# A change to a kernel

A Trainium2 kernel in raw Bass. Each change is traced through the code before it is run; then its result is given, and at the end why.

## The inputs

The reference program's inputs, by name, type and shape:

~~~text
x: float32 [16, 128, 256]
ctx_1024: float32 [16, 128, 256]
L0_attn_rkv_w: float32 [1536, 256]
L0_attn_out_w: float32 [256, 512]
L0_attn_time_decay: float32 [256]
L0_attn_time_first: float32 [256]
L0_attn_time_decay_rev: float32 [256]
L0_attn_time_first_rev: float32 [256]
L0_xattn_Wq: float32 [256, 256]
L0_xattn_bq: float32 [256]
L0_xattn_Wk: float32 [256, 256]
L0_xattn_bk: float32 [256]
L0_xattn_Wv: float32 [256, 256]
L0_xattn_bv: float32 [256]
L0_xattn_Wo: float32 [256, 256]
L0_xattn_bo: float32 [256]
L0_ffn_w_q: float32 [1024, 256]
L0_ffn_w_k: float32 [256, 256]
L0_ffn_w_v: float32 [256, 256]
L0_ffn_w_o: float32 [256, 1024]
L0_ffn_g1: float32 [256]
L0_ffn_g2: float32 [256]
L0_ffn_w_gate: float32 [8, 256]
L0_ffn_w1: float32 [8, 896, 256]
L0_ffn_w3: float32 [8, 896, 256]
L0_ffn_w2: float32 [8, 256, 896]
~~~

## The kernel

This version passes the check below. Parts that the changes do not touch are left out, as marked.

~~~python
from contextlib import ExitStack
import numpy as np
import concourse.bass as bass
from concourse import mybir
F32 = mybir.dt.float32
I32 = mybir.dt.int32
ALU = mybir.AluOpType
ACT = mybir.ActivationFunctionType
AX = mybir.AxisListType
P = 128
B, S, D = 16, 128, 256
TOK = B * S
DC = D // P
GROUPS, GB = 4, 4
GT = GB * S
UNITS = 4
# ... lines 17 to 22 left out
LEVELS = 15.0
TILES = 14
JOBS = 27
# ... lines 26 to 28 left out
MAGIC = 12582912.0
# ... lines 30 to 34 left out
class Steps:
    def __init__(self, eng, sem):
        self.eng, self.sem, self.start, self.base, self.at = eng, sem, 0, 0, 0
    def did(self, ins):
        ins.then_inc(self.sem, 1)
        self.at += 1
    def wait(self):
        self.eng.wait_ge(self.sem, self.base + self.at)
    def turn(self, i, per):
        self.base, self.at = self.start + i * per, 0
    def done(self, turns, per):
        assert self.at == per, f"{self.at} steps a turn, not {per}"
        self.start += turns * per
        self.base, self.at = self.start, 0
def wide(ap, n):
    p, a = ap.shape
    return ap.rearrange("p (a o) -> p a o", o=1).to_broadcast([p, a, n])
def each(ap, n):
    p, w = ap.shape
    return ap.rearrange("p (o w) -> p o w", o=1).to_broadcast([p, n, w])
class Shared:
    def __init__(self, nc, t, out, top):
        self.nc, self.t, self.out, self.top = nc, t, out, top
        self.steps = {}
        def dram(name, shape):
            return nc.dram_tensor(name, shape, F32, kind="Internal").ap()
        self.weights_d = dram("weights_d", (JOBS, P, TILES * P))
        self.mixed_d = dram("mixed_d", (TOK, D))
        self.crossed_d = dram("crossed_d", (TOK, D))
        self.hidden_d = dram("hidden_d", (TOK, D))
        self.normed_d = dram("normed_d", (TOK, D))
        self.sorted_d = dram("sorted_d", (SORTED, D))
        self.expert_d = dram("expert_d", (SORTED, D))
        self.banks = top.enter_context(nc.psum_tensor("banks", [P, 8, 512], F32))
        self.consts = self.buffer(top, "consts", [C_END])
        self.ident = self.consts[:, C_ID:C_ID + P]
        self.magic = self.buffer(top, "magic", [1])
        self.minus_half = self.buffer(top, "minus_half", [4])
        self.logits = self.buffer(top, "logits", [B, E])
        self.zeros = self.buffer(top, "zeros", [D])
        self.places = self.buffer(top, "places", [2, B], I32)
        self.shares = self.buffer(top, "shares", [2, B])
        self.block_expert = self.buffer(top, "block_expert", [BLOCKS], I32)
        self.s_consts = self.semaphore("s_consts")
        self.s_fill = self.semaphore("s_fill")
        self.s_zeroed = self.semaphore("s_zeroed")
        self.s_held = self.semaphore("s_held")
    def semaphore(self, name):
        return self.top.enter_context(self.nc.semaphore(name))
    def buffer(self, stack, name, shape, dt=F32):
        return stack.enter_context(self.nc.sbuf_tensor(name, [P] + shape, dt))
def prep_stage(k):
    nc, t, banks = k.nc, k.t, k.banks
    with ExitStack() as own:
        raw = [k.buffer(own, f"raw{j}", [TILES, P]) for j in range(3)]
        level = [k.buffer(own, f"level{j}", [TILES, P]) for j in range(3)]
        turned = [k.buffer(own, f"turned{j}", [TILES, P]) for j in range(3)]
# ... lines 92 to 192 stand in the diff
    with ExitStack() as own:
        x_turned = [k.buffer(own, f"x_turned{d}", [DC, TOK]) for d in range(2)]
        x_rows = k.buffer(own, "x_rows", [B, D])
        w_rkv = k.buffer(own, "w_rkv", [DC, 6 * D])
        w_out = k.buffer(own, "w_out", [UNITS, D])
        decay = k.buffer(own, "decay", [UNITS])
        first = k.buffer(own, "first", [UNITS])
        step_decay = k.buffer(own, "step_decay", [UNITS])
        top = [k.buffer(own, f"top{p}", [GB, S + 1]) for p in range(2)]
        gap = [k.buffer(own, f"gap{p}", [2, GT]) for p in range(2)]
        weight = [k.buffer(own, f"weight{p}", [4, GT]) for p in range(2)]
        values = [k.buffer(own, f"values{p}", [GT]) for p in range(2)]
        gate = [k.buffer(own, f"gate{p}", [GT]) for p in range(2)]
        new_value = [k.buffer(own, f"new_value{p}", [2, GT]) for p in range(2)]
        carry = [k.buffer(own, f"carry{p}", [2, GT + 1]) for p in range(2)]
        old_part = [k.buffer(own, f"old_part{p}", [2, GT]) for p in range(2)]
        ratio = [k.buffer(own, f"ratio{p}", [2, GT]) for p in range(2)]
        y = k.buffer(own, "y", [UNITS, GB, S])
        summed = k.buffer(own, "summed", [GB, D])
        mixed = k.buffer(own, "mixed", [GB, D])
        ln_stat = k.buffer(own, "ln_stat", [GB, 6])
        ln_mean = k.buffer(own, "ln_mean", [GB, 2])
        ln_eps = k.buffer(own, "ln_eps", [GB])
        ln_scale = k.buffer(own, "ln_scale", [GB])
    mix_loads = k.semaphore("mix_loads")
    decay_ready = k.semaphore("decay_ready")
    rkv_ready = k.semaphore("rkv_ready")
    vr_ready = k.semaphore("vr_ready")
    gaps_ready = k.semaphore("gaps_ready")
    weights_ready = k.semaphore("weights_ready")
    new_ready = k.semaphore("new_ready")
    scans_ready = k.semaphore("scans_ready")
    old_ready = k.semaphore("old_ready")
    unit_done = k.semaphore("unit_done")
    mix_out = k.semaphore("mix_out")
    mix_var = k.semaphore("mix_var")
    mix_scale = k.semaphore("mix_scale")
    mix_normed = k.semaphore("mix_normed")
    k.mix_stored = k.semaphore("mix_stored")
    mix_free = k.semaphore("mix_free")
    LOADS = 7
    FROM_PAST, FROM_NEW, OLD, NOW = range(4)
    def sync(sp):
        for src, dst in ((t["rkv_t"], w_rkv), (t["x_fwd_t"], x_turned[0]), (t["x_bwd_t"], x_turned[1])):
            sp.dma_start(dst[:, :, :], src.rearrange("(c p) n -> p c n", p=P)).then_inc(mix_loads, 16)
        sp.dma_start(decay[:, :], t["decay"]).then_inc(mix_loads, 16)
        sp.dma_start(first[:, :], t["first"]).then_inc(mix_loads, 16)
        sp.dma_start(w_out[:, :, :], t["out_t"].rearrange("(c p) n -> p c n", p=P)).then_inc(mix_loads, 16)
        sp.dma_start(x_rows[:, :, :], t["x"].rearrange("(b p) n -> p b n", p=P)).then_inc(mix_loads, 16)
        sp.sem_inc(mix_free, 1)
        with sp.Fori(0, GROUPS) as g:
            sp.wait_ge(mix_normed, g + 1)
            sp.dma_start(k.mixed_d[bass.ds(g * GT, GT), :].rearrange("(b p) n -> p b n", p=P),
                         mixed[:, :, :]).then_inc(k.mix_stored, 16)
            sp.wait_ge(k.mix_stored, 16 * g + 16)
            sp.sem_inc(mix_free, 1)
    def tensor(pe):
        pe.wait_ge(mix_loads, 16 * LOADS)
        def project(g, u, n, wait=True):
# ... lines 252 to 255 left out
            for m in range(3):
                for kc in range(DC):
                    col = (3 * d + m) * D + c * P
                    last = pe.matmul(banks[:, 3 * (u % 2) + m, :], w_rkv[:, kc, col:col + P],
                                     x_turned[d][:, kc, bass.ds(g * GT, GT)], start=(kc == 0), stop=(kc == DC - 1))
# ... lines 261 to 273 left out
        with pe.Fori(0, GROUPS - 1) as g:
# ... lines 275 to 280 left out
    def scalar(act):
        act.wait_ge(mix_loads, 16 * LOADS)
        act.activation(step_decay[:, :], decay[:, :], ACT.Exp).then_inc(decay_ready, 1)
        with act.Fori(0, GROUPS) as g:
            for u in range(UNITS):
# ... lines 286 to 288 left out
                act.activation(gate[p][:, :], banks[:, 3 * p, :], ACT.Exp, scale=-1.0)
                act.copy(values[p][:, :], banks[:, 3 * p + 2, :]).then_inc(vr_ready, 1)
                act.wait_ge(gaps_ready, n + 1)
                act.activation(weight[p][:, :, :], weight[p][:, :, :], ACT.Exp).then_inc(weights_ready, 1)
    def gpsimd(pool):
        with pool.Fori(0, GROUPS) as g:
# ... lines 295 to 307 left out
    def vector(dve):
        st = k.steps["dve"]
        def gaps(u, n):
# ... lines 311 to 321 left out
            dve.scalar_tensor_tensor(out=past, in0=before, scalar=step_decay[:, u:u + 1], in1=keys,
                                     op0=ALU.add, op1=ALU.subtract)
            st.did(dve.scalar_tensor_tensor(out=now, in0=keys, scalar=first[:, u:u + 1], in1=before,
                                            op0=ALU.add, op1=ALU.subtract))
# ... lines 326 to 338 left out
        def finish(u, n):
# ... lines 340 to 347 left out
            st.did(dve.reciprocal(ratio[p][:, 1, :], old_part[p][:, 1, :]))
# ... lines 349 to 352 left out
        def norm(g):
            for b in range(GB):
                if b % 2 == 0:
                    dve.wait_ge(mix_out, 2 * g + b // 2 + 1)
                last = dve.tensor_tensor(
                    summed[:, b:b + 1, :], banks[:, 6 + b // 2:7 + b // 2, (b % 2) * D:(b % 2 + 1) * D],
                    x_rows[:, bass.ds(GB * g + b, 1), :], ALU.add)
# ... lines 360 to 365 left out
            dve.sem_inc(k.s_held, 1)
# ... lines 367 to 373 left out
            for b in range(GB):
                last = dve.tensor_scalar(mixed[:, b, :], summed[:, b, :], ln_mean[:, b, 0:1], ln_scale[:, b:b + 1],
                                         ALU.subtract, ALU.mult)
# ... lines 377 to 381 left out
        dve.sem_inc(unit_done, 2)
# ... lines 383 to 385 left out
        st.done(1, 3)
        PER = 6 * UNITS + 3
        gaps(0, 0)
        st.done(1, 2)
        with dve.Fori(0, GROUPS - 1) as g:
            st.turn(g, PER)
# ... lines 392 to 397 left out
        st.done(GROUPS - 1, PER)
# ... lines 399 to 405 left out
        st.done(1, PER - 2)
    return sync, tensor, vector, scalar, gpsimd
def norm_stats(k, dve, st, stats, mean, eps, rows):
    st.did(dve.bn_stats(stats, rows))
    st.wait()
    dve.sem_inc(k.s_held, 1)
# ... lines 412 to 414 left out
def cross_stage(k):
    nc, t, banks = k.nc, k.t, k.banks
# ... lines 417 to 462 left out
    TURNS = B // 2
    TURN, QK, V, SCORES, PROBS_T, HEADS = 0, 1, 2, 3, 5, 7
    joined_read = k.semaphore("joined_read")
    def sync(sp):
# ... lines 467 to 471 left out
        for j in range(2):
            sp.sem_inc(k.cross_stored[j], 16)
        def load(j, n):
            sp.dma_start(x_in[j][:, :], k.mixed_d[bass.ds(n * S, S), :]).then_inc(rows_in[j], 16)
            sp.dma_start(ctx_t[j][:, :, :], t["ctx_t"].rearrange("(c p) n -> p c n", p=P)[
                :, :, bass.ds(n * S, S)]).then_inc(rows_in[j], 16)
        def store(j, n):
            sp.wait_ge(cross_normed, n + 1)
            sp.dma_start(k.crossed_d[bass.ds(n * S, S), :], crossed[j][:, :]).then_inc(k.cross_stored[j], 16)
        load(0, 0)
        load(1, 1)
        with sp.Fori(0, TURNS - 1) as i:
            for j in range(2):
# ... lines 485 to 487 left out
                load(j, n + 2)
# ... lines 489 to 492 left out
    def tensor(pe):
        pe.wait_ge(cross_loads, 16 * LOADS)
        pe.sem_inc(scores_ready, 2)
        pe.sem_inc(probs_turned, 4)
        def front(j, n, i, begin=False):
# ... lines 498 to 500 left out
            for c in range(DC):
                last = pe.transpose(banks[:, TURN, c * P:(c + 1) * P], x_in[j][:, c * P:(c + 1) * P], k.ident)
# ... lines 503 to 529 left out
        def sums(j, h, n):
            pe.wait_ge(exp_ready, 2 * n + h + 1)
            for m in range(2):
                pe.wait_ge(probs_t_ready, 4 * n + 2 * h + m + 1)
                for a in range(4):
                    last = pe.transpose(banks[:, PROBS_T + m, a * P:(a + 1) * P], probs[h][:, 4 * m + a, :], k.ident)
# ... lines 536 to 547 left out
        def back(j, n, more):
            pe.wait_ge(heads_ready, n + 2)
            pe.wait_ge(x_t_ready, n + 1 + more)
            for c in range(DC):
                last = pe.transpose(banks[:, TURN, c * P:(c + 1) * P],
                                    heads[j][:, HALF * c:HALF * (c + 1), :].rearrange("p h d -> p (h d)"), k.ident)
# ... lines 554 to 559 left out
        def element(j, n, i, more):
            if more:
                front(1 - j, n + 1, i + j)
            scores(j, 1, n)
            sums(j, 0, n)
            if more:
                scores(1 - j, 0, n + 1)
            sums(j, 1, n)
            back(j, n, more)
        front(0, 0, 0, True)
        scores(0, 0, 0, True)
        with pe.Fori(0, TURNS - 1) as i:
            for j in range(2):
                element(j, 2 * i + j, i, 1)
        element(0, B - 2, TURNS - 1, 1)
        element(1, B - 1, TURNS - 1, 0)
    def scalar(act):
        act.wait_ge(cross_loads, 16 * LOADS)
        act.sem_inc(heads_t_ready, 1)
        act.sem_inc(probs_t_ready, 2)
        def front(j, n):
            act.wait_ge(x_turned, n + 1)
            act.copy(x_t[j][:, :, :], banks[:, TURN, 0:D].rearrange("p (c s) -> p c s", c=DC)).then_inc(x_t_ready, 1)
            act.wait_ge(qk_ready, n + 1)
            for c in range(DC):
                act.activation(k_t[j][:, c, :], banks[:, QK, (DC + c) * P:(DC + c + 1) * P], ACT.Identity,
                               bias=bqk[:, DC + c:DC + c + 1])
            for c in range(DC):
                last = act.activation(q_t[j][:, c, :], banks[:, QK, c * P:(c + 1) * P], ACT.Identity,
                                      bias=bqk[:, c:c + 1])
            last.then_inc(qk_read, 1)
        def soften(h, n):
            act.wait_ge(scores_read, 2 * n + h + 1)
            act.activation(probs[h][:, :, :], probs[h][:, :, :], ACT.Exp, scale=float(XK) ** -0.5).then_inc(exp_ready, 1)
        def collect(h, n):
            for m in range(2):
                act.wait_ge(probs_turned, 4 * n + 2 * h + m + 5)
                act.copy(probs_t[h][:, 4 * m:4 * m + 4, :], banks[:, PROBS_T + m, :].rearrange(
                    "p (a s) -> p a s", a=4)).then_inc(probs_t_ready, 1)
        def back(j, n):
            act.wait_ge(heads_turned, n + 1)
            act.copy(heads_t[j][:, :, :], banks[:, TURN, 0:D].rearrange("p (c s) -> p c s", c=DC)).then_inc(
                heads_t_ready, 1)
        def element(j, n, more):
            if more:
                front(1 - j, n + 1)
            soften(1, n)
            collect(0, n)
            if more:
                soften(0, n + 1)
            collect(1, n)
            back(j, n)
        front(0, 0)
        soften(0, 0)
        with act.Fori(0, TURNS - 1) as i:
            for j in range(2):
                element(j, 2 * i + j, 1)
        element(0, B - 2, 1)
        element(1, B - 1, 0)
    def gpsimd(pool):
# ... lines 620 to 631 left out
        def element(j, n, i, more):
            if more:
                add_bias(1 - j, n + 1, i + j)
                spread_keys(1 - j, 0, n + 1)
                spread_keys(1 - j, 1, n + 1)
            pool.wait_ge(cross_var, n + 1)
            pool.tensor_tensor(ln[j][:, 9:10], ln[j][:, 8:9], k.minus_half[:, 0:1], ALU.pow).then_inc(cross_scale, 1)
# ... lines 639 to 641 left out
        with pool.Fori(0, TURNS - 1) as i:
            for j in range(2):
                element(j, 2 * i + j, i, 1)
        element(0, B - 2, TURNS - 1, 1)
        element(1, B - 1, TURNS - 1, 0)
    def vector(dve):
        st = k.steps["dve"]
# ... lines 649 to 652 left out
        def peaks(h, n):
            dve.wait_ge(scores_ready, 2 * n + h + 3)
            chunk = banks[:, SCORES:SCORES + 2, :].rearrange("p m (a s) -> p (m a) s", a=4)
            st.did(dve.tensor_reduce(peak[h][:, :], chunk, AX.X, ALU.max))
            st.wait()
            dve.wait_ge(probs_turned, 4 * n + 2 * h + 2)
            dve.tensor_tensor(probs[h][:, :, :], chunk, wide(peak[h][:, :], S), ALU.subtract).then_inc(scores_read, 1)
        def normalise(j, n):
            dve.wait_ge(heads_summed, n + 1)
            all_heads = banks[:, HEADS, 0:XH * (XK + 1)].rearrange("p (h d) -> p h d", h=XH)
            st.did(dve.reciprocal(total[:, :], all_heads[:, :, XK]))
# ... lines 664 to 666 left out
        def join(j, n, i):
# ... lines 668 to 674 left out
            dve.tensor_scalar(crossed[j][:, :], joined[j][:, :], ln[j][:, 6:7], ln[j][:, 9:10],
                              ALU.subtract, ALU.mult).then_inc(cross_normed, 1)
        def element(j, n, i, more):
            if more:
                take_values(1 - j, n + 1)
            peaks(1, n)
            if more:
                peaks(0, n + 1)
            normalise(j, n)
            join(j, n, i)
        dve.wait_ge(cross_loads, 16 * LOADS)
        dve.sem_inc(joined_read, 1)
        dve.sem_inc(heads_ready, 1)
# ... lines 688 to 691 left out
        st.done(1, 1)
        PER = 2 * 5
        with dve.Fori(0, TURNS - 1) as i:
            st.turn(i, PER)
            for j in range(2):
                element(j, 2 * i + j, i, 1)
        st.done(TURNS - 1, PER)
        element(0, B - 2, TURNS - 1, 1)
        element(1, B - 1, TURNS - 1, 0)
        st.done(1, PER - 1)
    return sync, tensor, vector, scalar, gpsimd
def attend_stage(k):
    nc, t, banks = k.nc, k.t, k.banks
    QKV = (QH + 2 * KVH) * HD
    with ExitStack() as own:
        weights = k.buffer(own, "attend_w", [3 * TILES, P])
# ... lines 708 to 740 left out
    LOADS, TURNS = 6, B // 2
    TURN, Q, KV, TURN4, TURN_K, O = 0, 1, 3, 4, 6, 6
    MAX, MIN, SCALE, INV, BASE, LOW, HIGH, TMP = range(8)
    HALF_HD = HD // 2
    def in_pipeline(emit, eng, st=None, per=None):
        with eng.Fori(0, TURNS - 1) as i:
            if st:
                st.turn(i, per)
            for j in range(2):
                emit(j, 2 * i + j, i, 2)
        if st:
            st.done(TURNS - 1, per)
        emit(0, B - 2, TURNS - 1, 1)
        emit(1, B - 1, TURNS - 1, 0)
    def sync(sp):
        for m in range(3):
            sp.dma_start(weights[:, TILES * m:TILES * (m + 1), :],
                         k.weights_d[m].rearrange("p (a b) -> p a b", a=TILES)).then_inc(s["attend_loads"], 16)
# ... lines 759 to 761 left out
        def load(dst, sem, n):
            sp.dma_start(dst[:, :], k.crossed_d[bass.ds(n * S, S), :]).then_inc(sem, 16)
        def element(j, n, i, more):
            if more == 2:
                sp.wait_ge(s["xn_ready"], n + 1)
                load(row_in[j], row_loaded[j], n + 2)
            sp.wait_ge(s["hn_ready"], n + 1)
            for src, dst in ((hidden, k.hidden_d), (normed, k.normed_d)):
                sp.dma_start(dst[bass.ds(n * S, S), :], src[j][:, :]).then_inc(attend_stored[j], 16)
            if more == 2:
                load(row_res[j], res_loaded[j], n + 2)
        for j in range(2):
            sp.sem_inc(attend_stored[j], 32)
            load(row_in[j], row_loaded[j], j)
            load(row_res[j], res_loaded[j], j)
        in_pipeline(element, sp)
        for j in range(2):
            sp.wait_ge(attend_stored[j], 32 * TURNS + 32)
    def tensor(pe):
# ... lines 781 to 783 left out
        def project(n):
# ... lines 785 to 787 left out
            for c in range(DC):
                last = pe.transpose(banks[:, TURN, c * P:(c + 1) * P], xn[:, c * P:(c + 1) * P], k.ident)
# ... lines 790 to 804 left out
        def turn_qk(n):
            first = isinstance(n, int) and n == 0
            pe.wait_ge(s["q_rot_ready"], n + 1)
            for m in range(2):
                if not first:
                    pe.wait_ge(s["probs_t2"], 2 * n)
                for a in range(4):
                    last = pe.transpose(banks[:, TURN4 + m, a * P:(a + 1) * P], q_rot[:, 4 * m + a, :], k.ident)
# ... lines 813 to 816 left out
            for a in range(KVH):
                last = pe.transpose(banks[:, TURN_K, a * P:(a + 1) * P], k_rot[:, a, :], k.ident)
# ... lines 819 to 825 left out
        def sums(j, n):
            pe.wait_ge(s["probs_ready"], n + 1)
            for m in range(2):
                for a in range(4):
                    last = pe.transpose(banks[:, TURN4 + m, a * P:(a + 1) * P], probs[:, 4 * m + a, :], k.ident)
# ... lines 831 to 844 left out
        def route(j, n):
            pe.wait_ge(s["hn_ready"], n + 1)
            for c in range(DC):
                last = pe.transpose(banks[:, TURN, c * P:(c + 1) * P], normed[j][:, c * P:(c + 1) * P], k.ident)
# ... lines 849 to 853 left out
        def element(j, n, i, more):
            if more:
                project(n + 1)
            sums(j, n)
            join(n, more)
            if more:
                turn_qk(n + 1)
                scores(n + 1)
            route(j, n)
# ... lines 863 to 865 left out
        element(0, 0, 0, 2)
        element(1, 1, 0, 2)
        with pe.Fori(1, TURNS - 1) as i:
            for j in range(2):
                element(j, 2 * i + j, i, 2)
        element(0, B - 2, TURNS - 1, 1)
        element(1, B - 1, TURNS - 1, 0)
    def scalar(act):
        act.wait_ge(s["attend_loads"], 16 * LOADS)
        def take_x(n):
            act.wait_ge(s["xn_turned"], n + 1)
            act.copy(xn_t[:, :, :], banks[:, TURN, 0:D].rearrange("p (c s) -> p c s", c=DC)).then_inc(s["xn_t_ready"], 1)
        def round_kv(j, n):
            act.wait_ge(s["kv_scaled"], n + 1)
            for a in range(2 * KVH):
                last = act.activation(kvq[j][:, a, :], banks[:, KV, a * HD:(a + 1) * HD], ACT.Identity,
                                      bias=k.magic[:, :], scale=kv_stat[:, INV, a:a + 1])
            last.then_inc(s["kv_rounded"], 1)
        def take_qk(n):
            for m in range(2):
                act.wait_ge(s["q_turned"], 3 * n + m + 1)
                act.copy(q_turn[:, 4 * m:4 * m + 4, :], banks[:, TURN4 + m, :].rearrange(
                    "p (a s) -> p a s", a=4)).then_inc(s["q_t_ready"], 1)
            act.wait_ge(s["q_turned"], 3 * n + 3)
            act.copy(k_turn[:, :, :], banks[:, TURN_K, 0:KVH * S].rearrange("p (a s) -> p a s", a=KVH)).then_inc(
                s["q_t_ready"], 1)
        def soften(n):
            act.wait_ge(s["peaked"], n + 1)
            for h in range(QH):
                last = act.activation(probs[:, h, :], probs[:, h, :], ACT.Exp, bias=low_peak[:, h:h + 1],
                                      accum_out=total[:, h:h + 1])
            last.then_inc(s["exped"], 1)
        def collect(n):
            for m in range(2):
                act.wait_ge(s["probs_turned2"], 2 * n + m + 1)
                act.copy(probs_turn[:, 4 * m:4 * m + 4, :], banks[:, TURN4 + m, :].rearrange(
                    "p (a s) -> p a s", a=4)).then_inc(s["probs_t2"], 1)
            for m in range(KVH):
                act.wait_ge(s["o_summed"], 2 * n + m + 1)
                act.copy(o_turn[:, REP * m:REP * (m + 1), :], banks[:, O + m, :].rearrange(
                    "p (a s) -> p a s", a=REP)).then_inc(s["o_t_ready"], 1)
        def take_logits(n):
            act.wait_ge(s["hn_turned"], n + 1)
            act.copy(hn_turn[:, :, :], banks[:, TURN, 0:D].rearrange("p (c s) -> p c s", c=DC)).then_inc(s["hn_t_ready"], 1)
            act.wait_ge(s["logits_ready"], n + 1)
            act.copy(k.logits[:, bass.ds(n, 1), :], banks[:, TURN:TURN + 1, D:D + E]).then_inc(k.logits_read, 1)
        def element(j, n, i, more):
            if more:
                take_x(n + 1)
            soften(n)
            if more:
                round_kv(1 - j, n + 1)
            collect(n)
            if more:
                take_qk(n + 1)
            take_logits(n)
# ... lines 922 to 924 left out
        in_pipeline(element, act)
    def gpsimd(pool):
# ... lines 927 to 930 left out
        def scale(a, name, n):
            pool.wait_ge(s[name + "_var"], n + 1)
            pool.tensor_tensor(rms[a][:, 2:3], rms[a][:, 1:2], k.minus_half[:, 0:1], ALU.pow).then_inc(s[name + "_scale"], 1)
        def element(j, n, i, more):
            if more:
                rotate(n + 1)
            pool.wait_ge(s["share_ready"], n + 1)
            pool.tensor_tensor(probs[:, :, :], probs[:, :, :], wide(share[:, :], S), ALU.mult).then_inc(s["probs_ready"], 1)
            if more == 2:
                scale(0, "xn", n + 2)
            scale(1, "hn", n)
        scale(0, "xn", 0)
        scale(0, "xn", 1)
        rotate(0)
        in_pipeline(element, pool)
    def vector(dve):
        st = k.steps["dve"]
# ... lines 948 to 973 left out
        def kv_stats(n):
# ... lines 975 to 977 left out
            dve.tensor_reduce(a[:, MAX, :], kv, AX.X, ALU.max)
            st.did(dve.tensor_reduce(a[:, MIN, :], kv, AX.X, ALU.min))
            st.wait()
            st.did(dve.tensor_tensor(a[:, TMP, :], a[:, MAX, :], a[:, MIN, :], ALU.subtract))
            st.wait()
            st.did(dve.tensor_scalar(a[:, SCALE, :], a[:, TMP, :], 1e-5, 1.0 / LEVELS, ALU.max, ALU.mult))
            st.wait()
            dve.reciprocal(a[:, INV, :], a[:, SCALE, :]).then_inc(s["kv_scaled"], 1)
            dve.wait_ge(s["kv_scaled"], n + 1)
            st.did(dve.scalar_tensor_tensor(out=a[:, TMP, :], in0=a[:, MIN, :], scalar=-1.0, in1=a[:, INV, :],
                                            op0=ALU.mult, op1=ALU.mult))
            st.wait()
            st.did(dve.tensor_scalar(a[:, BASE, :], a[:, TMP, :], MAGIC, MAGIC, ALU.add, ALU.subtract))
            st.wait()
            st.did(dve.tensor_scalar(a[:, TMP, :], a[:, BASE, :], 0.0, LEVELS, ALU.max, ALU.min))
            st.wait()
            st.did(dve.tensor_scalar(a[:, LOW, :], a[:, TMP, :], -1.0, MAGIC, ALU.mult, ALU.add))
            st.wait()
            st.did(dve.tensor_scalar(a[:, HIGH, :], a[:, LOW, :], LEVELS, None, ALU.add))
            st.wait()
        def kv_finish(j, n):
            a, x = kv_stat, kvq[j]
            dve.wait_ge(s["kv_rounded"], n + 1)
            for g in range(2 * KVH):
                last = dve.tensor_scalar(x[:, g, :], x[:, g, :], a[:, LOW, g:g + 1], a[:, HIGH, g:g + 1], ALU.max, ALU.min)
            st.did(last)
            st.wait()
            for g in range(2 * KVH):
                last = dve.tensor_scalar(x[:, g, :], x[:, g, :], MAGIC, a[:, SCALE, g:g + 1], ALU.subtract, ALU.mult)
# ... lines 1007 to 1016 left out
        def mask_scores(n):
# ... lines 1018 to 1023 left out
            dve.tensor_reduce(low_peak[:, :], probs[:, :, :], AX.X, ALU.max, negate=True).then_inc(s["peaked"], 1)
        def shares(n):
            dve.wait_ge(s["exped"], n + 1)
            dve.reciprocal(share[:, :], total[:, :]).then_inc(s["share_ready"], 1)
# ... lines 1028 to 1038 left out
        def element(j, n, i, more):
            mask_scores(n)
            if more:
                rotate_q(n + 1)
                kv_stats(n + 1)
            shares(n)
            if more:
                kv_finish(1 - j, n + 1)
            if more == 2:
                x_stats(j, n + 2, i + 1)
            h_stats(j, n, i)
            if more == 2:
                x_norm(j, n + 2)
            h_norm(j, n)
# ... lines 1053 to 1059 left out
        st.done(1, 13)
        PER = 2 * (11 + 3)
        with dve.Fori(0, TURNS - 1) as i:
            st.turn(i, PER)
            for j in range(2):
                element(j, 2 * i + j, i, 2)
        st.done(TURNS - 1, PER)
        element(0, B - 2, TURNS - 1, 1)
        element(1, B - 1, TURNS - 1, 0)
        st.done(1, PER - 13)
    return sync, tensor, vector, scalar, gpsimd
def route_stage(k):
    nc, t, banks = k.nc, k.t, k.banks
# ... lines 1073 to 1085 left out
        before = k.buffer(own, "before", [E, B])
# ... lines 1087 to 1113 left out
    def gpsimd(pool):
# ... lines 1115 to 1117 left out
        for b in range(B):
            for m in range(2):
                pool.indirect_dma_start(
                    out=k.sorted_d, out_offset=bass.IndirectOffsetOnAxis(ap=k.places[:, m, b:b + 1], axis=0),
                    in_=rows[:, b, :], in_offset=None).then_inc(scattered, 16)
    def vector(dve):
        st = k.steps["dve"]
# ... lines 1125 to 1128 left out
        def choose(m, logits):
            step(dve.tensor_reduce(peak[:, m, :], logits, AX.X, ALU.max))
# ... lines 1131 to 1133 left out
            step(dve.tensor_reduce(index[:, m, :], key[:, :, :], AX.X, ALU.min))
# ... lines 1135 to 1137 left out
        step(dve.tensor_reduce(norm[:, 0, :], k.logits[:, :, :], AX.X, ALU.max))
        step(dve.tensor_tensor(less[:, :, :], k.logits[:, :, :], wide(norm[:, 0, :], E), ALU.subtract))
# ... lines 1140 to 1144 left out
        dve.sem_inc(second_ready, 1)
        dve.wait_ge(second_exped, 1)
        step(dve.tensor_scalar(norm[:, 1, :], second[:, :], 1.0, None, ALU.add))
        step(dve.reciprocal(k.shares[:, 0, :], norm[:, 1, :]))
# ... lines 1149 to 1154 left out
        step(dve.tensor_tensor(before[:, :, :], upto[:, :, :], counts[:, :, :], ALU.subtract))
        a = per_expert
        step(dve.tensor_tensor(a[:, TOTAL, :], upto[:, :, B - 1], before[:, :, 0], ALU.subtract))
        step(dve.tensor_scalar(a[:, NEED, :], a[:, TOTAL, :], 1.0 / ROWS, 0.5 - 0.5 / ROWS, ALU.mult, ALU.add))
        step(dve.tensor_scalar(a[:, BLOCKS_E, :], a[:, NEED, :], MAGIC, MAGIC, ALU.add, ALU.subtract))
        step(dve.tensor_tensor_scan(a[:, UPTO_E, :], ones[:, 0:E], a[:, BLOCKS_E, :], 0.0, ALU.mult, ALU.add))
        step(dve.tensor_tensor(a[:, BEGIN, :], a[:, UPTO_E, :], a[:, BLOCKS_E, :], ALU.subtract))
        step(dve.scalar_tensor_tensor(out=a[:, SHIFT, :], in0=a[:, BEGIN, :], scalar=float(ROWS), in1=before[:, :, 0],
                                      op0=ALU.mult, op1=ALU.subtract))
        step(dve.tensor_tensor(place[:, :, :], RANK.rearrange("p (b e) -> p b e", b=B), each(a[:, SHIFT, :], B), ALU.add))
        step(dve.tensor_tensor(place[:, :, :], place[:, :, :], before[:, :, :].rearrange("p e b -> p b e"), ALU.add))
        for m in range(2):
            step(dve.tensor_tensor(hit[m][:, :, :], place[:, :, :], chosen[m][:, :, :], ALU.mult))
            step(dve.tensor_reduce(sums[:, m, :], hit[m][:, :, :], AX.X, ALU.add))
# ... lines 1169 to 1171 left out
        step(dve.tensor_reduce(block_sum[:, 0, :], passed[:, :, :], AX.X, ALU.add))
        step(dve.tensor_scalar(block_sum[:, 1, :], block_sum[:, 0, :], float(E - 1), None, ALU.min))
        dve.tensor_copy(k.block_expert[:, :], block_sum[:, 1, :]).then_inc(k.blocks_ready, 1)
        st.done(1, st.at)
    return sync, tensor, vector, scalar, gpsimd
def experts_stage(k):
    nc, t, banks = k.nc, k.t, k.banks
    HALVES = ROWS // P
    with ExitStack() as own:
        weights = [k.buffer(own, f"expert_w{j}", [3 * TILES, P]) for j in range(2)]
# ... lines 1182 to 1197 left out
    TURNS = (BLOCKS - 1) // 2
    assert BLOCKS % 2
    def in_pipeline(emit, eng):
        with eng.Fori(0, TURNS - 1) as i:
            for j in range(2):
                emit(j, 2 * i + j, i, 2)
        emit(0, BLOCKS - 3, TURNS - 1, 2)
        emit(1, BLOCKS - 2, TURNS - 1, 1)
        emit(0, BLOCKS - 1, TURNS, 0)
    def sync(sp):
        def load(j, n):
            expert = sp.value_load(k.block_expert[0:1, bass.ds(n, 1)], min_val=0, max_val=E - 1)
            sp.dma_start(weights[j][:, :, :].rearrange("p (o a) b -> p o (a b)", o=3),
                         k.weights_d[bass.ds(3 * expert + 3, 3)].rearrange("o p n -> p o n")).then_inc(weights_in[j], 16)
            sp.dma_start(rows[j][:, :, :], k.sorted_d[bass.ds(n * ROWS, ROWS), :].rearrange(
                "(a p) d -> p a d", p=P)).then_inc(block_in[j], 16)
        def element(j, n, i, more):
            if more == 2:
                sp.wait_ge(y_summed, n + 1)
                load(j, n + 2)
            sp.wait_ge(y_ready, n + 3)
            sp.dma_start(k.expert_d[bass.ds(n * ROWS, ROWS), :].rearrange("(a p) d -> p a d", p=P),
                         y[j][:, :, :]).then_inc(expert_stored[j], 16)
        for j in range(2):
            sp.sem_inc(expert_stored[j], 16)
        sp.wait_ge(k.blocks_ready, 1)
        load(0, 0)
        load(1, 1)
        in_pipeline(element, sp)
        sp.wait_ge(expert_stored[0], 16 * (TURNS + 2))
        sp.wait_ge(expert_stored[1], 16 * (TURNS + 1))
    def tensor(pe):
        def turn(j, n, i):
            pe.wait_ge(block_in[j], 16 * i + 16)
            for c in range(DC):
                for a in range(HALVES):
                    last = pe.transpose(banks[:, TURN + j, (c * HALVES + a) * P:(c * HALVES + a + 1) * P],
                                        rows[j][:, a, c * P:(c + 1) * P], k.ident)
            last.then_inc(block_turned, 1)
        def element(j, n, i, more):
            w = weights[j]
            pe.wait_ge(weights_in[j], 16 * i + 16)
            pe.wait_ge(rows_t_ready, n + 1)
            for f in range(FC):
                g = FC * n + f
                pe.wait_ge(up_ready, g + 1)
                for m in range(2):
                    for c in range(DC):
                        last = pe.matmul(banks[:, UP + (FC * j + f) % 2, m * ROWS:(m + 1) * ROWS],
                                         w[:, m * TILES + f * DC + c, :], rows_t[j][:, c, :],
                                         start=(c == 0), stop=(c == DC - 1))
                last.then_inc(up_summed, 1)
            if more:
                turn(1 - j, n + 1, i + j)
            pe.wait_ge(y_ready, n + 1)
            for a in range(HALVES):
                for f in range(FC):
                    if a == 0:
                        pe.wait_ge(up_ready, FC * n + f + 3)
                    last = pe.matmul(banks[:, Y + j, a * D:(a + 1) * D], up[j][:, f, a * P:(a + 1) * P],
                                     w[:, 2 * TILES + DC * f:2 * TILES + DC * (f + 1), :].rearrange("p c d -> p (c d)"),
                                     start=(f == 0), stop=(f == FC - 1))
            last.then_inc(y_summed, 1)
        turn(0, 0, 0)
        in_pipeline(element, pe)
    def scalar(act):
        def take_rows(j, n):
            act.wait_ge(block_turned, n + 1)
            act.copy(rows_t[j][:, :, :].rearrange("p c s -> p (c s)"), banks[:, TURN + j, :]).then_inc(rows_t_ready, 1)
        def element(j, n, i, more):
            for f in range(FC):
                act.wait_ge(up_summed, FC * n + f + 1)
                act.activation(silu[(FC * j + f) % 2][:, :], banks[:, UP + (FC * j + f) % 2, 0:ROWS],
                               ACT.Silu).then_inc(silu_ready, 1)
            if more:
                take_rows(1 - j, n + 1)
            act.wait_ge(y_summed, n + 1)
            act.wait_ge(expert_stored[j], 16 * i + 16)
            act.copy(y[j][:, :, :].rearrange("p a d -> p (a d)"), banks[:, Y + j, :]).then_inc(y_ready, 1)
        act.sem_inc(y_ready, 2)
        take_rows(0, 0)
        in_pipeline(element, act)
    def vector(dve):
        def element(j, n, i, more):
            for f in range(FC):
                dve.wait_ge(silu_ready, FC * n + f + 1)
                dve.tensor_tensor(up[j][:, f, :], silu[(FC * j + f) % 2][:, :],
                                  banks[:, UP + (FC * j + f) % 2, ROWS:2 * ROWS], ALU.mult).then_inc(up_ready, 1)
        dve.sem_inc(up_ready, 2)
        in_pipeline(element, dve)
# ... lines 1288 to 1290 left out
def finish_stage(k):
    nc, t = k.nc, k.t
    GROUP = 4
    N_GROUPS = B // GROUP
    with ExitStack() as own:
# ... lines 1296 to 1302 left out
        scale = k.buffer(own, "finish_scale", [GROUP])
# ... lines 1304 to 1307 left out
    finish_scale = k.semaphore("finish_scale")
    finish_normed = k.semaphore("finish_normed")
    finish_stored = k.semaphore("finish_stored")
    def sync(sp):
        sp.sem_inc(gather_begin, 1)
        sp.dma_start(h[:, :, :], k.hidden_d.rearrange("(b p) n -> p b n", p=P)).then_inc(finish_loads, 16)
        sp.dma_start(x[:, :, :], k.crossed_d.rearrange("(b p) n -> p b n", p=P)).then_inc(finish_loads, 16)
        with sp.Fori(0, N_GROUPS) as g:
            sp.wait_ge(finish_normed, g + 1)
            sp.dma_start(k.out[bass.ds(g * GROUP * P, GROUP * P), :].rearrange("(b p) n -> p b n", p=P),
                         decoded[:, bass.ds(GROUP * g, GROUP), :]).then_inc(finish_stored, 16)
        sp.wait_ge(finish_stored, 16 * N_GROUPS)
    def gpsimd(pool):
        pool.wait_ge(gather_begin, 1)
        def gather(g):
            for b in range(GROUP * g, GROUP * (g + 1)):
                for m in range(2):
                    pool.indirect_dma_start(
                        out=taken[m][:, b, :], out_offset=None, in_=k.expert_d,
                        in_offset=bass.IndirectOffsetOnAxis(ap=k.places[:, m, b:b + 1], axis=0)).then_inc(gathered[g % 2], 16)
        gather(0)
        for g in range(N_GROUPS):
# ... lines 1330 to 1334 left out
            pool.tensor_tensor(scale[:, :], eps[:, :], k.minus_half[:, 0:GROUP], ALU.pow).then_inc(finish_scale, 1)
    def vector(dve):
        st = k.steps["dve"]
# ... lines 1338 to 1342 left out
        for g in range(N_GROUPS):
            tiles = range(GROUP * g, GROUP * (g + 1))
            dve.wait_ge(gathered[g % 2], 32 * GROUP * (g // 2 + 1))
            for m in range(2):
                for b in tiles:
# ... lines 1348 to 1351 left out
            for a, b in enumerate(tiles):
# ... lines 1353 to 1361 left out
            for a, b in enumerate(tiles):
                last = dve.tensor_scalar(decoded[:, b, :], h[:, b, :], mean[:, a, 0:1], scale[:, a:a + 1],
                                         ALU.subtract, ALU.mult)
            last.then_inc(finish_normed, 1)
        st.done(1, st.at)
# ... lines 1367 to 1372 left out
def decoder_layer(nc, t, out):
    with ExitStack() as top:
        k = Shared(nc, t, out, top)
        stages = [stage(k) for stage in STAGES]
        s_dve = k.semaphore("dve_steps")
# ... lines 1378 to 1392 left out
        def _(dve):
            k.steps["dve"] = Steps(dve, s_dve)
            dve.memset(k.magic[:, :], MAGIC).then_inc(k.s_fill, 1)
# ... lines 1396 to 1428 left out
def laid_out(x, ctx_1024, L0_attn_rkv_w, L0_attn_out_w, L0_attn_time_decay, L0_attn_time_first,
# ... lines 1430 to 1435 left out
    tiles = [qkv.reshape(-1, P, DC, P).transpose(1, 2, 0, 3).reshape(P, -1, P),
             L0_ffn_w_o.reshape(DC, P, QH, P).transpose(1, 2, 0, 3).reshape(P, -1, P)]
    tiles.append(np.zeros((P, 3 * TILES - sum(a.shape[1] for a in tiles), P), np.float32))
    jobs = [np.concatenate(tiles, axis=1).reshape(P, 3, TILES * P).transpose(1, 0, 2)]
    for e in range(E):
        for w in (L0_ffn_w1, L0_ffn_w3):
            jobs.append(w[e].reshape(FC, P, DC * P).transpose(1, 0, 2).reshape(1, P, TILES * P))
        jobs.append(L0_ffn_w2[e].reshape(DC, P, FC, P).transpose(1, 2, 0, 3).reshape(1, P, TILES * P))
    arrays = {
# ... lines 1445 to 1457 left out
        "weight_jobs": np.concatenate(jobs),
# ... lines 1459 to 1472 left out
~~~

## The check

Each version is built for the chip and then run in the instruction-level simulator with its race detector on. The run must end, and the outputs must be finite and agree with the reference within bounds. A version can fail by a data race, a semaphore race, a deadlock, NaN or inf, wrong values, a read of memory that it has not written, or a refusal by the build. The simulator fills memory that was never written with NaN and refuses most reads of bytes that still belong to an earlier tile. The race detector takes semaphore waits and drains, with what follows from them, as order. Queue order serves between TensorE's matmuls and transposes, except in the row-tile case below; on another engine it does not order a compute instruction's write after an earlier compute instruction's read, whatever the distance. It also counts as data races, when nothing orders them, two engines on one PSUM bank and 32-partition quadrant, reads included; two matmuls from different row tiles of one tiling mode into one bank and quadrant; and two Pool instructions in which different Q7 cores both read or both write the same 16 partitions, the cores being counted from each operand's start partition. A wait on an engine's compute instruction covers its earlier compute instructions. Most reads of SBUF or PSUM bytes last written under another tensor's name are refused, padding included.

## Change 1, to the kernel above

~~~diff
--- before.py
+++ after.py
@@ -92,101 +92,129 @@
         stat = [k.buffer(own, f"stat{j}", [8, TILES]) for j in range(3)]
     raw_in = [k.semaphore(f"raw_in{j}") for j in range(3)]
     stored = [k.semaphore(f"stored{j}") for j in range(3)]
-    slot_free = k.semaphore("slot_free")
     scale_ready = k.semaphore("scale_ready")
     rounded = k.semaphore("rounded")
     clipped = k.semaphore("clipped")
+    pool_clipped = k.semaphore("pool_clipped")
     tiles_turned = k.semaphore("tiles_turned")
     bank_read = k.semaphore("bank_read")
     dequantised = k.semaphore("dequantised")
     TURNS, BANKS_JOB = JOBS // 3, 4
+    DVE_TILES = 10
     MAX, MIN, SCALE, INV, BASE, LOW, HIGH, TMP = range(8)
+    def in_pipeline(emit, eng, st=None, per=None):
+        with eng.Fori(0, TURNS - 1) as i:
+            if st:
+                st.turn(i, per)
+            for j in range(3):
+                emit(j, 3 * i + j, i, 3)
+        if st:
+            st.done(TURNS - 1, per)
+        for j in range(3):
+            emit(j, JOBS - 3 + j, TURNS - 1, 2 - j)
     def sync(sp):
-        sp.sem_inc(slot_free, 3)
-        with sp.Fori(0, TURNS) as i:
-            for j in range(3):
-                sp.wait_ge(slot_free, 3 * i + j + 1)
-                sp.dma_start(raw[j][:, :, :], t["weight_jobs"][bass.ds(3 * i + j, 1)].rearrange(
-                    "o p (a b) -> (o p) a b", a=TILES)).then_inc(raw_in[j], 16)
-            for j in range(3):
-                sp.wait_ge(bank_read, (3 * i + j + 2) * BANKS_JOB)
-                sp.dma_start(k.weights_d[bass.ds(3 * i + j, 1)].rearrange("o p (a b) -> (o p) a b", a=TILES),
-                             turned[j][:, :, :]).then_inc(stored[j], 16)
-            for j in range(3):
-                sp.wait_ge(stored[j], 16 * i + 16)
-                sp.sem_inc(slot_free, 1)
+        def load(j, n):
+            sp.dma_start(raw[j][:, :, :], t["weight_jobs"][bass.ds(n, 1)].rearrange(
+                "o p (a b) -> (o p) a b", a=TILES)).then_inc(raw_in[j], 16)
+        def element(j, n, i, more):
+            if more == 3:
+                sp.wait_ge(rounded, n + 1)
+                load(j, n + 3)
+            sp.wait_ge(bank_read, (n + 2) * BANKS_JOB)
+            sp.dma_start(k.weights_d[bass.ds(n, 1)].rearrange("o p (a b) -> (o p) a b", a=TILES),
+                         turned[j][:, :, :]).then_inc(stored[j], 16)
+        for j in range(3):
+            load(j, j)
+            sp.sem_inc(stored[j], 16)
+        in_pipeline(element, sp)
+        for j in range(3):
+            sp.wait_ge(stored[j], 16 * (TURNS + 1))
     def vector(dve):
         st = k.steps["dve"]
-        PER = 3 * 8
-        with dve.Fori(0, TURNS) as i:
-            st.turn(i, PER)
-            for j in range(3):
-                a = stat[j]
-                dve.wait_ge(raw_in[j], 16 * i + 16)
-                dve.tensor_reduce(a[:, MAX, :], raw[j][:, :, :], AX.X, ALU.max)
-                st.did(dve.tensor_reduce(a[:, MIN, :], raw[j][:, :, :], AX.X, ALU.min))
-                st.wait()
-                st.did(dve.tensor_tensor(a[:, TMP, :], a[:, MAX, :], a[:, MIN, :], ALU.subtract))
-                st.wait()
-                st.did(dve.tensor_scalar(a[:, SCALE, :], a[:, TMP, :], 1e-5, 1.0 / LEVELS, ALU.max, ALU.mult))
-                st.wait()
-                st.did(dve.reciprocal(a[:, INV, :], a[:, SCALE, :]))
-                st.wait()
-                st.did(dve.scalar_tensor_tensor(out=a[:, TMP, :], in0=a[:, MIN, :], scalar=-1.0,
-                                                in1=a[:, INV, :], op0=ALU.mult, op1=ALU.mult))
-                st.wait()
-                st.did(dve.tensor_scalar(a[:, BASE, :], a[:, TMP, :], MAGIC, MAGIC, ALU.add, ALU.subtract))
-                st.wait()
-                st.did(dve.tensor_scalar(a[:, TMP, :], a[:, BASE, :], 0.0, LEVELS, ALU.max, ALU.min))
-                st.wait()
-                st.did(dve.tensor_scalar(a[:, LOW, :], a[:, TMP, :], -1.0, MAGIC, ALU.mult, ALU.add))
-                st.wait()
-                dve.tensor_scalar(a[:, HIGH, :], a[:, LOW, :], LEVELS, None, ALU.add).then_inc(scale_ready, 1)
-            for j in range(3):
-                a = stat[j]
-                dve.wait_ge(rounded, 3 * i + j + 1)
-                for n in range(TILES):
-                    last = dve.tensor_scalar(level[j][:, n, :], level[j][:, n, :], a[:, LOW, n:n + 1],
-                                             a[:, HIGH, n:n + 1], ALU.max, ALU.min)
-                last.then_inc(clipped, 1)
-        st.done(TURNS, PER)
+        def steps_of(j, i):
+            a = stat[j]
+            dve.wait_ge(raw_in[j], 16 * i + 16)
+            dve.tensor_reduce(a[:, MAX, :], raw[j][:, :, :], AX.X, ALU.max)
+            st.did(dve.tensor_reduce(a[:, MIN, :], raw[j][:, :, :], AX.X, ALU.min))
+            st.wait()
+            st.did(dve.tensor_tensor(a[:, TMP, :], a[:, MAX, :], a[:, MIN, :], ALU.subtract))
+            st.wait()
+            st.did(dve.tensor_scalar(a[:, SCALE, :], a[:, TMP, :], 1e-5, 1.0 / LEVELS, ALU.max, ALU.mult))
+            st.wait()
+            st.did(dve.reciprocal(a[:, INV, :], a[:, SCALE, :]))
+            st.wait()
+            st.did(dve.scalar_tensor_tensor(out=a[:, TMP, :], in0=a[:, MIN, :], scalar=-1.0,
+                                            in1=a[:, INV, :], op0=ALU.mult, op1=ALU.mult))
+            st.wait()
+            st.did(dve.tensor_scalar(a[:, BASE, :], a[:, TMP, :], MAGIC, MAGIC, ALU.add, ALU.subtract))
+            st.wait()
+            st.did(dve.tensor_scalar(a[:, TMP, :], a[:, BASE, :], 0.0, LEVELS, ALU.max, ALU.min))
+            st.wait()
+            st.did(dve.tensor_scalar(a[:, LOW, :], a[:, TMP, :], -1.0, MAGIC, ALU.mult, ALU.add))
+            st.wait()
+            dve.tensor_scalar(a[:, HIGH, :], a[:, LOW, :], LEVELS, None, ALU.add).then_inc(scale_ready, 1)
+        def element(j, n, i, more):
+            if more:
+                steps_of((j + 1) % 3, i + (j + 1) // 3)
+            dve.wait_ge(rounded, n + 1)
+            for a in range(DVE_TILES):
+                last = dve.tensor_scalar(level[j][:, a, :], level[j][:, a, :], stat[j][:, LOW, a:a + 1],
+                                         stat[j][:, HIGH, a:a + 1], ALU.max, ALU.min)
+            last.then_inc(clipped, 1)
+        steps_of(0, 0)
+        st.done(1, 8)
+        in_pipeline(element, dve, st, 24)
+        st.done(1, 16)
     def scalar(act):
-        with act.Fori(0, TURNS) as i:
-            for j in range(3):
-                act.wait_ge(scale_ready, 3 * i + j + 1)
-                for n in range(TILES):
-                    last = act.activation(level[j][:, n, :], raw[j][:, n, :], ACT.Identity, bias=k.magic[:, :],
-                                          scale=stat[j][:, INV, n:n + 1])
-                last.then_inc(rounded, 1)
-            for j in range(3):
-                for b in range(BANKS_JOB):
-                    n = min(4, TILES - 4 * b)
-                    act.wait_ge(tiles_turned, (3 * i + j) * BANKS_JOB + b + 1)
-                    act.copy(turned[j][:, 4 * b:4 * b + n, :],
-                                    banks[:, 4 * (j % 2) + b, 0:n * P].rearrange("p (a b) -> p a b", a=n)).then_inc(bank_read, 1)
+        def round_levels(j, n):
+            act.wait_ge(scale_ready, n + 1)
+            for a in range(TILES):
+                last = act.activation(level[j][:, a, :], raw[j][:, a, :], ACT.Identity, bias=k.magic[:, :],
+                                      scale=stat[j][:, INV, a:a + 1])
+            last.then_inc(rounded, 1)
+        def take_tiles(j, n, i):
+            act.wait_ge(stored[j], 16 * i + 16)
+            for b in range(BANKS_JOB):
+                tiles = min(4, TILES - 4 * b)
+                act.wait_ge(tiles_turned, n * BANKS_JOB + b + 1)
+                act.copy(turned[j][:, 4 * b:4 * b + tiles, :],
+                         banks[:, 4 * (j % 2) + b, 0:tiles * P].rearrange("p (a b) -> p a b", a=tiles)).then_inc(bank_read, 1)
+        def element(j, n, i, more):
+            if more > 1:
+                round_levels((j + 2) % 3, n + 2)
+            take_tiles(j, n, i)
+        round_levels(0, 0)
+        round_levels(1, 1)
+        in_pipeline(element, act)
     def gpsimd(pool):
-        with pool.Fori(0, TURNS) as i:
-            for j in range(3):
-                pool.wait_ge(clipped, 3 * i + j + 1)
-                pool.sem_inc(k.s_held, 1)
-                for n in range(TILES):
-                    last = pool.tensor_scalar(level[j][:, n, :], level[j][:, n, :], -MAGIC,
-                                              stat[j][:, SCALE, n:n + 1], ALU.add, ALU.mult)
-                last.then_inc(dequantised, 1)
+        def element(j, n, i, more):
+            pool.wait_ge(rounded, n + 1)
+            pool.sem_inc(k.s_held, 1)
+            for a in range(DVE_TILES, TILES):
+                last = pool.tensor_scalar(level[j][:, a, :], level[j][:, a, :], stat[j][:, LOW, a:a + 1],
+                                          stat[j][:, HIGH, a:a + 1], ALU.max, ALU.min)
+            last.then_inc(pool_clipped, 1)
+            pool.wait_ge(clipped, n + 1)
+            pool.wait_ge(pool_clipped, n + 1)
+            pool.sem_inc(k.s_held, 1)
+            for a in range(TILES):
+                last = pool.tensor_scalar(level[j][:, a, :], level[j][:, a, :], -MAGIC,
+                                          stat[j][:, SCALE, a:a + 1], ALU.add, ALU.mult)
+            last.then_inc(dequantised, 1)
+        in_pipeline(element, pool)
     def tensor(pe):
+        def element(j, n, i, more):
+            pe.wait_ge(dequantised, n + 1)
+            for b in range(BANKS_JOB):
+                if j == 0:
+                    pe.wait_ge(bank_read, n * BANKS_JOB + b + 1)
+                if j == 2:
+                    pe.wait_ge(bank_read, (n - 1) * BANKS_JOB + b + 1)
+                for a in range(min(4, TILES - 4 * b)):
+                    last = pe.transpose(banks[:, 4 * (j % 2) + b, a * P:(a + 1) * P], level[j][:, 4 * b + a, :], k.ident)
+                last.then_inc(tiles_turned, 1)
         pe.sem_inc(bank_read, BANKS_JOB)
-        with pe.Fori(0, TURNS) as i:
-            for j in range(3):
-                pe.wait_ge(dequantised, 3 * i + j + 1)
-                for b in range(BANKS_JOB):
-                    if j == 0:
-                        pe.wait_ge(bank_read, 3 * i * BANKS_JOB + b + 1)
-                    if j == 2:
-                        pe.wait_ge(bank_read, (3 * i + 1) * BANKS_JOB + b + 1)
-                    for n in range(min(4, TILES - 4 * b)):
-                        last = pe.transpose(banks[:, 4 * (j % 2) + b, n * P:(n + 1) * P],
-                                            level[j][:, 4 * b + n, :], k.ident)
-                    last.then_inc(tiles_turned, 1)
+        in_pipeline(element, pe)
     return sync, tensor, vector, scalar, gpsimd
 def mix_stage(k):
     nc, t, banks = k.nc, k.t, k.banks
~~~

### Trace

1. The diff, hunk by hunk.
 - Semaphores: `slot_free` goes and `pool_clipped` comes; `DVE_TILES = 10`; a local `in_pipeline` runs 8 turns of 3 jobs, then 3 tail jobs with `more` 2, 1, 0.
 - sync: `load` and `element`; touches `raw[j]`, `turned[j]`, `raw_in`, `stored`, and waits on `rounded` and `bank_read`.
 - vector: `steps_of` writes `stat[j]` one job ahead; the clip covers tiles 0 to 9.
 - scalar: rounding runs two jobs ahead; `take_tiles` gains a wait on `stored[j]`.
 - gpsimd: Pool clips tiles 10 to 13, waits for both clips, then dequantises 14 tiles.
 - tensor: the same transposes, with counts written in `n`.

2. Loop counts. JOBS is 27 and TURNS is 9, so the loop covers n = 0..23 and the tail n = 24, 25, 26. `steps_of(0, 0)` makes 8 steps, matching `st.done(1, 8)`. A turn has three calls, 24 steps. The tail calls it for jobs 25 and 26 only, 16 steps, matching `st.done(1, 16)`. At j = 2, `steps_of(0, i + 1)` waits `raw_in[0]` at 16(i+1)+16, which is job 3i+3. The counts agree.

3. Does `raw[j]` get overwritten early? `load(j, n + 3)` follows `sp.wait_ge(rounded, n + 1)`. For job 3 that is rounded 1, so ACT has read `raw[0]`. ACT began after `scale_ready` 1, which follows the DVE reductions. Loads run to job 26 at n = 23. Closed by that wait.

4. Is `turned[j]` protected? `stored[j]` starts at 16 by `sem_inc`; job 0 waits 16, job 3 waits 32 (store of job 0), job 26 waits 16·8+16 = 144. The final sync wait is 160 = 16 + 9·16. Can different increments meet the first wait? The store of job 0 needs `bank_read` 8, which needs ACT past that wait, so only the `sem_inc` can. The store waits `(n + 2) * BANKS_JOB`: PE's 4 plus 4 for each of n+1 jobs. Exact.

5. PSUM banks. Jobs with j = 0 and 2 use banks 0 to 3, j = 1 uses 4 to 7. For job 3, `n * BANKS_JOB + b + 1` is 13 + b: 4 initial, 8 for jobs 0 and 1, then copy b of job 2, the last user of that bank. For job 2 the wait is 5 + b, copy b of job 0. For job 4 the last user is job 1, covered by job 3's earlier wait of at least 13. No bank conflict.

6. `level[j]`. ACT rounds job n+2 in element n, overwriting the slot of job n-1. In element n-1, `take_tiles` waited for all four `tiles_turned` of job n-1, so PE's reads are complete; those followed `dequantised`, hence the Pool and DVE accesses. For job 3 (ACT element 1), job 0's 4 turns came in element 0. DVE and Pool split the tiles 0..9 and 10..13, disjoint bytes. Pool dequantises after both `clipped` and `pool_clipped`, so its own read after write has a semaphore, which the Trainium skill's GPSIMD page asks for between Pool instructions where cores may differ; here the partitions are also the same.

7. Can the pipeline stop? ACT element 0 needs `scale_ready` 3, job 2, which DVE makes in element 1 after `rounded` 1; that increment is from `round_levels(0, 0)`. `raw_in[2]` is preloaded. ACT element 1 needs job 3's scale: DVE element 2 needs `rounded` 2 from ACT's prologue, and load 3 needs `rounded` 1. A middle trip, ACT element 10: `scale_ready` 13 needs load 12, issued in sync element 9 after `bank_read` of job 8, which ACT has copied. No cycle appears.

8. `stat[j]`. Writer: DVE `steps_of` for job n+1, in element n. The slot last served job n-2. Outside `steps_of` itself, its readers are ACT (`INV`), DVE's own clip (`LOW`, `HIGH`), and Pool (`LOW`, `HIGH` in its clip, `SCALE` in its dequantise). Is each reader finished before the rewrite?
 - ACT: DVE element n-1 waited `rounded` at n, which covers job n-2. Closed.
 - DVE's own clip: the `st.wait()` calls of `steps_of` for job n, in element n-1, wait on later DVE instructions and so cover the clip of job n-2. Closed.
 - Pool: step 9.

9. Pool against DVE, with n = 2. DVE element 2 runs `steps_of(0, i + 1)` for job 3 and writes `stat[0]`. Pool's job 0 reads `stat[j][:, SCALE, a:a + 1]` with j = 0. The waits DVE has passed by then are `raw_in[0]` at 32, `raw_in` for jobs 1 and 2, `rounded` 1 and 2, and its own steps. Load 3 was issued in sync element 0 after only `sp.wait_ge(rounded, n + 1)`, rounded 1, before that element's `bank_read` wait. `rounded` 1 and 2 come from ACT's prologue, which waits only for scales. None of these follows `dequantised` 1 or `pool_clipped` 1. DVE has no wait on either semaphore.

10. Does a later job gain an order through ACT or sync? At n = 10, DVE rewrites `stat[2]` for job 11, and Pool's job 8 reads it. Load 11 is issued in sync element 8 after `rounded` 9; sync element 7 waited `bank_read` 36, which is 4 + 4·8, jobs 0 to 7. DVE element 9 waited `rounded` 10, issued in ACT element 7 ahead of `take_tiles` of job 7. So every path covers Pool through job 7 and stops one short of job 8. The last trip, job 26 over job 23, has the same shape.

11. The removed code held this order. Sync used to load a slot after `slot_free`, incremented after `stored[j]`, which followed `bank_read`, the transposes and `dequantised` of that slot's job. The new load goes out on `rounded` alone, which covers `raw` but not the Pool reads of `stat`. `pool.sem_inc(k.s_held, 1)` is an increment by Pool, and nothing in the printed DVE code waits on it. Engines share no queue, and the Trainium skill states that they run in parallel and synchronise only through semaphores.

12. Weighing. DVE's rewrites of `SCALE`, `LOW` and `HIGH` in `stat[j]` are unordered with Pool's reads of them for the job three earlier, first at job 3 against job 0. The gap is missing on every schedule, so a detector working from waits should report it even where Pool finishes in time. The semaphores, banks, step counts and progress hold. Values could go wrong only if Pool runs late, which ranks below the race itself. The forecast is a data race on `stat`.

Verdict before the run: it fails with a data race (chance of passing: 5 in 100).

### Result

The version failed with a data race.

~~~text
RaceCondition: Single-core race (core 0)
WRITE(stat0) without proper synchronization with prior op READ(stat0) which is Pool instruction #10, but this WRITE is only synchronized with Pool instructions through #4.
Prior Instruction I-4207 :  PL TensorScalarPtr out=[dt.float32@level0_set:[[1792, 128], [1, 128]]] in=[dt.float32@level0_set:[[1792, 128], [1, 128]], -12582912, dt.float32@stat0_set+28:[[112, 128], [1, 1]]] op0=AluOpType.add reverse0=False op1=AluOpType.mult reverse1=False apply_transpose=False is_tensor_scalar_addr=False is_scalar_tensor_tensor=False is_tensor_tensor_scan=False negate_second_output=False 
Current Instruction I-2136 : DVE TensorScalarPtr wait:S[dve_steps]>=R[DVE_tmp_2133] out=[dt.float32@stat0_set+28:[[112, 128], [1, 14]]] in=[dt.float32@stat0_set+98:[[112, 128], [1, 14]], 0.00001, 0.06666666666666667] op0=AluOpType.max reverse0=False op1=AluOpType.mult reverse1=False apply_transpose=False is_tensor_scalar_addr=False is_scalar_tensor_tensor=False is_tensor_tensor_scan=False negate_second_output=False  update:S[dve_steps]++1
~~~

## Trying a fix

Step 9 found it: DVE's I-2136 writes `stat0` at +28, row `SCALE`; Pool's #10, I-4207, reads that row while dequantising tile 0. DVE is ordered only through Pool #4. `steps_of` in element n needs Pool's dequantise of job n-2.

~~~diff
--- before.py
+++ after.py
@@ -156,4 +156,5 @@
         def element(j, n, i, more):
             if more:
+                dve.wait_ge(dequantised, n + 1)
                 steps_of((j + 1) % 3, i + (j + 1) // 3)
             dve.wait_ge(rounded, n + 1)
@@ -188,4 +189,5 @@
         in_pipeline(element, act)
     def gpsimd(pool):
+        pool.sem_inc(dequantised, 2)
         def element(j, n, i, more):
             pool.wait_ge(rounded, n + 1)
@@ -205,5 +207,5 @@
     def tensor(pe):
         def element(j, n, i, more):
-            pe.wait_ge(dequantised, n + 1)
+            pe.wait_ge(dequantised, n + 3)
             for b in range(BANKS_JOB):
                 if j == 0:
~~~

With 2 added at the start, n + 1 on `dequantised` covers jobs 0 to n-2, the last users of the slot; PE's n + 3 still covers job n. Pool's job n-2 needs only earlier DVE clips, so no cycle forms. All increments of `dequantised` come from Pool in order, which guards against a semaphore race. The remaining risk is a second fault hidden behind the first, perhaps in lines left out. Chance of passing: 88 in 100.

The patched version passed the check.

The run confirms the added order; it was not run on a chip. It cures the fault: job 3 waits for 3, that is 2 plus job 0's dequantise. Given up is some overlap, since the `MAX` and `MIN` reductions also wait, though Pool reads neither. "Pool's job n-2 needs only earlier DVE clips" is false: its `rounded` wait also rests on ACT's rounding, hence on DVE's `scale_ready`. No cycle follows.

## Why change 1 failed

The deciding rule comes from the Trainium skill's big-picture page: engines run in parallel and synchronise only through semaphores, and unsynced access is a real hazard. Before the change, `slot_free` came after `stored[j]`, hence after `bank_read`, the transposes and `dequantised`; that ordered the reload, and so the rewrite. A chip could therefore dequantise with another job's scales (not run).

The trace in hindsight. The forecast was right. Step 9 decided it: it took `stat[0]`, job 3 against job 0, listed DVE's waits and found none after `dequantised` 1. Step 10 carries it on: at job 11 the paths together cover Pool through job 7 (36 = 4 + 4·8), one short of job 8. Step 11 found the lost order in `slot_free`. Step 10's "every path" is too wide: ACT makes `rounded` 10 ahead of `take_tiles` of job 7, so that path covers Pool only through job 6, and it is the reload that reaches job 7; the conclusion stands. Step 11's remark on `k.s_held` reaches only the printed DVE code. The patched version adds one wait, on `dequantised`, with a matching start value and PE count; its pass agrees with steps 3 to 7, which closed `raw`, `turned`, the banks, `level` and progress.

To carry over. When a load's gate is loosened from the whole slot's completion to one reader's, list every buffer the old gate protected indirectly. Here the per-slot statistics, which another engine still read, lost their order and needed one again.
